# A change to a kernel

A Trainium2 kernel in Tile for eight cores. Each change is traced through the code before it is run; then its result is given, and at the end why.

## The inputs

From the reference program:

~~~python
kernel_name = 'mk_sandwich_d1_jaxref_r8_531cce'
~~~

The reference program's inputs, by name, type and shape, before any split over the cores:

~~~text
L0_attn_x: bfloat16 [4, 1024, 128]
L0_attn_wq: bfloat16 [128, 32]
L0_attn_bq: bfloat16 [32]
L0_attn_wqc: bfloat16 [32, 0]
L0_attn_bqc: bfloat16 [0]
L0_attn_wqr: bfloat16 [128, 128]
L0_attn_bqr: bfloat16 [128]
L0_attn_wkv: bfloat16 [128, 32]
L0_attn_bkv: bfloat16 [32]
L0_attn_wkr: bfloat16 [128, 128]
L0_attn_bkr: bfloat16 [128]
L0_attn_wkc: bfloat16 [32, 0]
L0_attn_bkc: bfloat16 [0]
L0_attn_wv: bfloat16 [32, 128]
L0_attn_bv: bfloat16 [128]
L0_attn_wo: bfloat16 [128, 128]
L0_attn_bo: bfloat16 [128]
L0_ffn_ln_scale: bfloat16 [128]
L0_ffn_ln_bias: bfloat16 [128]
L0_ffn_gate_w: bfloat16 [8, 128]
L0_ffn_Wg: bfloat16 [8, 128, 256]
L0_ffn_Wu: bfloat16 [8, 128, 256]
L0_ffn_Wd: bfloat16 [8, 256, 128]
L0_ffn_sWg: bfloat16 [128, 256]
L0_ffn_sWu: bfloat16 [128, 256]
L0_ffn_sWd: bfloat16 [256, 128]
~~~

## The kernel

This version passes the check below.

~~~python
import math
import numpy as np
import ml_dtypes
import concourse.bass as bass
import concourse.tile as tile
from concourse import mybir
F32 = mybir.dt.float32
BF16 = mybir.dt.bfloat16
ACT = mybir.ActivationFunctionType
ALU = mybir.AluOpType
NE = 8
SCALE = 1.0 / math.sqrt(8.0)
def input_shard_spec():
    return {"L0_attn_x": (("core_a", "core_b"), None, None)}
def _tables():
    inv = 1.0 / 10000.0 ** (np.arange(0, 128, 2, dtype=np.float32) / 128)
    ang = np.arange(1024, dtype=np.float32)[:, None] * inv[None, :]
    emb = np.concatenate([ang, ang], axis=-1)
    cos = np.cos(emb).T.astype(np.float32)
    sin = np.sin(emb).T.astype(np.float32)
    sin[:64] *= -1.0
    cs = np.stack([cos, sin], axis=1)
    own = cs.reshape(128, 2, 4, 2, 2, 64)
    csk = cs.reshape(128, 2, 4, 256)
    csm = np.stack([np.concatenate([csk, own[:, :, :, :, h, :].reshape(128, 2, 4, 128)], axis=3).transpose(0, 2, 1, 3)
                    for h in range(2)])
    i = np.arange(128)[:, None] % 64
    k = np.arange(128)[None, :]
    ml = np.stack([np.where((k - 64 * h >= 1) & (np.minimum(k - 64 * h - 1, 63) == i), -30000.0, 0.0) for h in range(2)])
    mr = (i >= np.arange(64)[None, :]).astype(np.float32)
    dm = np.concatenate([ml, np.stack([mr, mr])], axis=2)
    bf = ml_dtypes.bfloat16
    return csm.astype(bf), dm.astype(bf)
def kernel(tc, ins, outs):
    nc = tc.nc
    out = outs[0]
    g = {k: ins["L0_" + k] for k in (
        "attn_x", "attn_wqr", "attn_bqr", "attn_wkv", "attn_bkv", "attn_wkr", "attn_bkr",
        "attn_wv", "attn_bv", "attn_wo", "attn_bo", "ffn_ln_scale", "ffn_ln_bias",
        "ffn_gate_w", "ffn_Wg", "ffn_Wu", "ffn_Wd", "ffn_sWg", "ffn_sWu", "ffn_sWd")}
    x = g["attn_x"]
    csm_np, dm_np = _tables()
    csm_d = nc.inline_tensor(csm_np, name="csm_tab")
    dm_d = nc.inline_tensor(dm_np, name="dm_tab")
    idb_d = nc.inline_tensor(np.eye(128).astype(ml_dtypes.bfloat16), name="idb_tab")
    idf_d = nc.inline_tensor(np.eye(128).astype(np.float32), name="idf_tab")
    pm = np.zeros((128, 8), np.float32)
    for p in range(128):
        pm[p, (p // 8) % 8] = 1.0
    pm_d = nc.inline_tensor(np.repeat(pm[:, :, None], 128, axis=2).astype(ml_dtypes.bfloat16), name="pm_tab")
    half = nc.sync.partition_id() % 2
    half_pe = nc.tensor.partition_id() % 2
    from contextlib import ExitStack
    with ExitStack() as es:
        cst = es.enter_context(tc.sbuf_pool(name="cst", bufs=1))
        wrk = es.enter_context(tc.sbuf_pool(name="wrk", bufs=2))
        hpool = es.enter_context(tc.sbuf_pool(name="hp", bufs=4))
        ppool = es.enter_context(tc.sbuf_pool(name="pp", bufs=8))
        big = es.enter_context(tc.psum_pool(name="big", bufs=2))
        accp = es.enter_context(tc.psum_pool(name="accp", bufs=1))
        gup = es.enter_context(tc.psum_pool(name="gup", bufs=2))
        sml = es.enter_context(tc.psum_pool(name="sml", bufs=1))
        def T(shape, dt, name):
            return cst.tile(shape, dt, name=name)
        xk = T([128, 8, 128], BF16, "xk")
        xr = x[0].rearrange("(j p) e -> p j e", p=128)
        idb = T([128, 128], BF16, "idb")
        wk = T([128, 192], BF16, "wk")
        wq = T([128, 192], BF16, "wq")
        csm = T([128, 4, 2, 384], BF16, "csm")
        brow = T([128, 4, 192], BF16, "brow")
        oneb = T([128, 256], BF16, "oneb")
        rowb = T([10, 128], BF16, "rowb")
        wkv = T([128, 128], BF16, "wkv")
        wv = T([128, 128], BF16, "wv")
        xo = T([128, 4, 128], BF16, "xo")
        dm = T([128, 192], BF16, "dm")
        pmk = T([128, 8, 128], BF16, "pmk")
        idf = T([128, 128], F32, "idf")
        wob = T([128, 128], BF16, "wob")
        bo1 = T([1, 128], BF16, "bo1")
        vz = T([128, 8, 4, 160], BF16, "vz")
        epsc = T([128, 1], F32, "epsc")
        dum = T([128, 1], F32, "dum")
        nc.vector.memset(epsc[:], 1e-5)
        nc.vector.memset(oneb[:], 1.0)
        nc.gpsimd.memset(brow[:].bitcast(F32), 0.0)
        nc.gpsimd.memset(wkv[:], 0.0)
        nc.gpsimd.memset(wv[:], 0.0)
        dps = gup.tile([128, 512], F32, name="dps", tag="gu")
        for n in range(15):
            nc.tensor.matmul(dps[:, 0:256], lhsT=oneb[:, 0:128], rhs=oneb[:], start=True, stop=True)
        for j in range(8):
            nc.vector.memset(vz[:, j].bitcast(F32), 0.0)
        nc.sync.dma_start(out=xk[:, 0:2, :], in_=xr[:, 0:2, :])
        nc.scalar.activation(dum[:], epsc[:], ACT.Sqrt)
        nc.sync.dma_start(out=xk[:, 2:4, :], in_=xr[:, 2:4, :])
        nc.sync.dma_start(out=wk[:, 0:128], in_=g["attn_wkr"][:, :])
        nc.gpsimd.dma_start(out=brow[0:1, 0, 0:128], in_=g["attn_bkr"][:].unsqueeze(0))
        nc.gpsimd.dma_start(out=brow[0:1, 1, 0:128], in_=g["attn_bqr"][:].unsqueeze(0))
        nc.sync.dma_start(out=wq[:, 0:128], in_=g["attn_wqr"][:, :])
        nc.scalar.dma_start(out=xk[:, 4:8, :], in_=xr[:, 4:8, :])
        nc.scalar.dma_start(out=idb[:], in_=idb_d[:, :])
        nc.gpsimd.dma_start(out=brow[0:1, 2, 0:32], in_=g["attn_bkv"][:].unsqueeze(0))
        nc.gpsimd.dma_start(out=brow[0:1, 3, 0:128], in_=g["attn_bv"][:].unsqueeze(0))
        nc.sync.dma_start(out=csm[:, 0], in_=csm_d[bass.ds(half, 1), :, 0].squeeze(0))
        nc.scalar.dma_start(out=wkv[:, 0:32], in_=g["attn_wkv"][:, :])
        nc.sync.dma_start(out=csm[:, 1], in_=csm_d[bass.ds(half, 1), :, 1].squeeze(0))
        nc.sync.dma_start(out=wv[0:32, :], in_=g["attn_wv"][:, :])
        nc.sync.dma_start(out=pmk[:], in_=pm_d[:, :, :])
        nc.sync.dma_start(out=csm[:, 2:4], in_=csm_d[bass.ds(half, 1), :, 2:4].squeeze(0))
        nc.sync.dma_start(out=dm[:], in_=dm_d[bass.ds(half, 1), :, :].squeeze(0))
        nc.sync.dma_start(out=wob[:], in_=g["attn_wo"][:, :])
        nc.sync.dma_start(out=bo1[:], in_=g["attn_bo"][:].unsqueeze(0))
        nc.sync.dma_start(out=rowb[0:8, :], in_=g["ffn_gate_w"][:, :])
        nc.sync.dma_start(out=rowb[8:9, :], in_=g["ffn_ln_scale"][:].unsqueeze(0))
        nc.sync.dma_start(out=rowb[9:10, :], in_=g["ffn_ln_bias"][:].unsqueeze(0))
        xov = x[0].rearrange("(c a h r) e -> h a r c e", a=2, h=2, r=64)
        for a in range(2):
            nc.sync.dma_start(out=xo[64 * a:64 * a + 64, :, :], in_=xov[bass.ds(half, 1), a].squeeze(0))
        nc.sync.dma_start(out=idf[:], in_=idf_d[:, :])
        WG = T([128, 9, 256], BF16, "WG")
        WU = T([128, 9, 256], BF16, "WU")
        WD = T([128, 9, 2, 128], BF16, "WD")
        nc.sync.dma_start(out=WG[:, 8, :], in_=g["ffn_sWg"][:, :])
        nc.sync.dma_start(out=WU[:, 8, :], in_=g["ffn_sWu"][:, :])
        nc.sync.dma_start(out=WD[:, 8], in_=g["ffn_sWd"][:, :].rearrange("(i p) d -> p i d", p=128))
        nc.sync.dma_start(out=WG[:, 0:8, :], in_=g["ffn_Wg"].rearrange("n e i -> e n i"))
        nc.sync.dma_start(out=WU[:, 0:8, :], in_=g["ffn_Wu"].rearrange("n e i -> e n i"))
        for i in range(2):
            nc.sync.dma_start(out=WD[:, 0:8, i, :], in_=g["ffn_Wd"][:, 128 * i:128 * i + 128, :].rearrange("n p d -> p n d"))
        st = T([128, 8, 6], F32, "st")
        mv = T([128, 8, 2], F32, "mv")
        rs = T([128, 8], F32, "rs")
        sd = T([128, 8], F32, "sd")
        xn = T([128, 8, 128], BF16, "xn")
        xnT = T([128, 8, 128], BF16, "xnT")
        xnv = xnT[:].rearrange("p j (h r) -> p j h r", h=2)
        kq = T([128, 4, 384], BF16, "kq")
        qz = T([128, 8, 512], BF16, "qz")
        ckv = T([128, 1024], BF16, "ckv")
        gelus = []
        def st_stats(s):
            for j in (2 * s, 2 * s + 1):
                nc.vector.bn_stats(st[:, j, :], xk[:, j, :])
            for j in (2 * s, 2 * s + 1):
                nc.vector.bn_aggr(mv[:, j, :], st[:, j, :])
            sl = slice(2 * s, 2 * s + 2)
            nc.scalar.activation(sd[:, sl], mv[:, sl, 1], ACT.Sqrt, bias=epsc[:])
        def st_norm(s):
            sl = slice(2 * s, 2 * s + 2)
            nc.vector.reciprocal(rs[:, sl], sd[:, sl])
            tp = accp.tile([128, 2, 128], BF16, name="tp", tag="acc")
            for i in range(2):
                j = 2 * s + i
                nc.vector.tensor_scalar(xn[:, j, :], xk[:, j, :], mv[:, j, 0:1], rs[:, j:j + 1], ALU.subtract, ALU.mult)
                nc.tensor.transpose(tp[:, i, :], xn[:, j, :], idb[:])
            nc.scalar.copy(xnT[:, sl, :], tp[:])
        def st_mm(s):
            bb = gup.tile([128, 512], F32, name="bb", tag="gu")
            ab = big.tile([128, 2, 512], F32, name="ab", tag="big")
            cv = sml.tile([128, 256], F32, name="cv", tag="sml")
            for (dst, i) in ((bb, 1), (ab, 0)):
                for (w_, n, c0, wd, rhs) in ((wk, 0, 0, 256, xnT[:, 2 * s:2 * s + 2, :]),
                                             (wq, 1, 256, 128, xnv[:, 2 * s:2 * s + 2, bass.ds(half_pe, 1), :])):
                    o = dst[:, c0:c0 + wd] if i else dst[:, 0, c0:c0 + wd]
                    nc.tensor.matmul(o, lhsT=w_[:, 64 * i:64 * i + 128], rhs=rhs, start=True, stop=False)
                    nc.tensor.matmul(o, lhsT=brow[:, n, 64 * i:64 * i + 128], rhs=oneb[:, 0:wd], start=False, stop=True)
            bt = wrk.tile([128, 384], BF16, name="bt")
            t1 = wrk.tile([128, 384], BF16, name="t1")
            t2 = wrk.tile([128, 384], BF16, name="t2")
            nc.scalar.copy(bt[:], bb[:, 0:384])
            nc.gpsimd.tensor_tensor(t2[:], bt[:], csm[:, s, 1, :], ALU.mult)
            nc.vector.tensor_tensor(t1[:], ab[:, 0, 0:384], csm[:, s, 0, :], ALU.mult)
            nc.vector.tensor_add(t1[:], t1[:], t2[:])
            gelus.append(nc.scalar.activation(kq[:, s, :], t1[:], ACT.Gelu))
            nc.vector.tensor_tensor(qz[:, :, 128 * s:128 * s + 128], kq[:, s, 256:384].unsqueeze(1).to_broadcast([128, 8, 128]), pmk[:], ALU.mult)
            nc.tensor.matmul(cv[:], lhsT=wkv[:], rhs=xnT[:, 2 * s:2 * s + 2, :], start=True, stop=False)
            nc.tensor.matmul(cv[:], lhsT=brow[:, 2, 0:128], rhs=oneb[:], start=False, stop=True)
            gelus.append(nc.scalar.activation(ckv[:, 256 * s:256 * s + 256], cv[:], ACT.Gelu))
        def st_v(s):
            vv = accp.tile([128, 2, 128], F32, name="vv", tag="acc")
            for i in range(2):
                j = 2 * s + i
                nc.tensor.matmul(vv[:, i, :], lhsT=ckv[:, 128 * j:128 * j + 128], rhs=wv[:], start=True, stop=True)
            for i in range(2):
                j = 2 * s + i
                nc.scalar.copy(vz[:, j].rearrange("p r (m w) -> p r m w", w=40)[:, :, :, 0:8],
                               vv[:, i, :].rearrange("p (r m d) -> p r m d", r=4, m=4))
        nc.gpsimd.tensor_copy(wk[:, 128:192], wk[:, 0:64])
        nc.gpsimd.tensor_copy(brow[0:1, 0:2, 128:192], brow[0:1, 0:2, 0:64])
        nc.gpsimd.tensor_copy(wq[:, 128:192], wq[:, 0:64])
        st_stats(0)
        st_stats(1)
        st_norm(0)
        st_stats(2)
        st_mm(0)
        st_norm(1)
        st_stats(3)
        st_mm(1)
        st_norm(2)
        st_v(0)
        st_mm(2)
        st_norm(3)
        st_v(1)
        st_mm(3)
        st_v(2)
        st_v(3)
        em = T([128, 4, 32], BF16, "em")
        ones = T([128, 128], F32, "ones")
        mhalf = T([128, 8], F32, "mhalf")
        ebase = T([128, 8], F32, "ebase")
        mr8 = T([128, 4, 8], F32, "mr8")
        nc.gpsimd.memset(em[:], 0.0)
        for m in range(4):
            nc.gpsimd.memset(em[:, m, 8 * m:8 * m + 8], 1.0)
        nc.gpsimd.memset(ones[:], 1.0)
        nc.gpsimd.memset(mhalf[:], -0.5)
        nc.gpsimd.memset(ebase[:], math.e)
        nc.gpsimd.memset(mr8[:], 3.0e38)
        wst = T([128, 6], F32, "wst")
        wmv = T([128, 2], F32, "wmv")
        wo32 = T([128, 128], F32, "wo32")
        bo32 = T([1, 128], F32, "bo32")
        colb = T([128, 10], F32, "colb")
        gws = T([128, 8], F32, "gws")
        gwl = T([128, 8], F32, "gwl")
        gcb = T([128, 8], F32, "gcb")
        bst = T([1, 6], F32, "bst")
        bob = T([128, 128], F32, "bob")
        bmv = T([1, 2], F32, "bmv")
        bvc = T([128, 1], F32, "bvc")
        def consts():
            nc.vector.bn_stats(wst[:], wob[:])
            nc.vector.bn_aggr(wmv[:], wst[:])
            nc.vector.tensor_scalar(wo32[:], wob[:], wmv[:, 0:1], None, ALU.subtract)
            nc.vector.bn_stats(bst[:], bo1[:])
            nc.vector.bn_aggr(bmv[:], bst[:])
            nc.vector.tensor_scalar(bo32[:], bo1[:], bmv[:, 0:1], None, ALU.subtract)
            cb_ps = sml.tile([128, 10], BF16, name="cb_ps", tag="sml")
            nc.tensor.transpose(cb_ps[:], rowb[:], idb[0:10, 0:10])
            nc.vector.tensor_copy(colb[:], cb_ps[:])
            bc_ps = sml.tile([128, 1], F32, name="bc_ps", tag="sml")
            nc.tensor.matmul(bc_ps[:], lhsT=brow[:, 3, 0:128], rhs=oneb[:, 0:1], start=True, stop=True)
            nc.vector.tensor_copy(bvc[:], bc_ps[:])
            bw_ps = sml.tile([1, 128], F32, name="bw_ps", tag="sml")
            nc.tensor.matmul(bw_ps[:], lhsT=bvc[:], rhs=wo32[:], start=True, stop=True)
            nc.vector.tensor_add(bo32[:], bo32[:], bw_ps[:])
            bb_ps = sml.tile([128, 128], F32, name="bb_ps", tag="sml")
            nc.tensor.matmul(bb_ps[:], lhsT=ones[0:1, :], rhs=bo32[:], start=True, stop=True)
            nc.vector.tensor_copy(bob[:], bb_ps[:])
            nc.vector.tensor_scalar(gws[:], colb[:, 0:8], colb[:, 8:9], None, ALU.mult)
            nc.vector.tensor_scalar(gwl[:], colb[:, 0:8], colb[:, 9:10], None, ALU.mult)
            gc_ps = sml.tile([128, 8], F32, name="gc_ps", tag="sml")
            nc.tensor.matmul(gc_ps[:], lhsT=ones[:], rhs=gwl[:], start=True, stop=True)
            nc.vector.tensor_copy(gcb[:], gc_ps[:])
        yb = [T([128, 128], BF16, f"yb{c}") for c in range(4)]
        ev = [T([128, 8, 128], BF16, f"ev{c}") for c in range(4)]
        cc = es.enter_context(tc.collective(replica_groups=[list(range(8))], shared_outs=[e_[:] for e_ in ev], sems=4))
        ov = out.rearrange("b (c a h r) e -> c a h r b e", a=2, h=2, r=64)
        def share(c):
            inc = cc.remote_dma_broadcast_einops(ev[c][:], yb[c][:], remote_sem=cc.sems[c], repeat="R p f -> S p R f")
            cc.wait_inc(cc.sems[c], inc, acquire=[ev[c][:]])
            for a in range(2):
                for h in range(2):
                    eng = nc.scalar if c == 3 and a == 1 else nc.sync
                    eng.dma_start(out=ov[c, a, h], in_=ev[c][64 * a:64 * a + 64].rearrange("r (b h) e -> r h b e", h=2)[:, h])
        def groups_of(c):
            per_m = [[(m, j, 2 * c if j <= 2 * c else 2 * c + 1, 128 if j <= 2 * c else 64) for j in range(2 * c + 2)] for m in range(4)]
            if c == 0:
                gs = [per_m[0] + per_m[1], per_m[2] + per_m[3]]
            elif c == 1:
                gs = per_m
            elif c == 2:
                gs = []
                for h in range(2):
                    gs += [per_m[2 * h][0:4], per_m[2 * h + 1][0:4], per_m[2 * h][4:6] + per_m[2 * h + 1][4:6]]
            else:
                gs = []
                for m in range(4):
                    gs += [per_m[m][0:4], per_m[m][4:8]]
            res = []
            for gr in gs:
                o, lst = 0, []
                for (m, j, q0, w) in gr:
                    lst.append((m, j, q0, w, o))
                    o += w
                res.append((lst, o))
            return res
        def emit_scores(c, lst, W):
            Ps = []
            for rp in range(2):
                S = big.tile([128, 2, 512], F32, name="S", tag="big")
                P = ppool.tile([128, 2, 512], BF16, name="P")
                for (m, j, q0, w, off) in lst:
                    for i in range(2):
                        pe(nc.tensor.matmul(S[:, i, off:off + w],
                                            lhsT=kq[64 * i:64 * i + 64, j // 2, 128 * (j % 2):128 * (j % 2) + 128],
                                            rhs=qz[64 * i:64 * i + 64, 4 * rp + m, 64 * q0:64 * q0 + w], start=True, stop=(j < 2 * c),
                                            skip_group_check=True))
                    if j >= 2 * c:
                        for i in range(2):
                            pe(nc.tensor.matmul(S[:, i, off:off + 64], lhsT=dm[64 * i:64 * i + 64, 0:128], rhs=dm[64 * i:64 * i + 64, 128:192],
                                                start=False, stop=True, skip_group_check=True))
                exps.append(nc.scalar.activation(P[:, :, 0:W], S[:, :, 0:W], ACT.Exp, scale=SCALE))
                ei = exps[-1]
                if c == 0:
                    for gi_ in gelus:
                        tc.add_manual_dep(ei.ins, gi_.ins.name, mybir.DependencyInfo(mybir.DependencyClass.NoSync, mybir.DependencyReason.DATA),
                                          reason="table order")
                Ps.append(P)
                yield Ps
        accs, started = {}, {}
        last_pe = [None]
        exps = []
        NOSYNC = mybir.DependencyInfo(mybir.DependencyClass.NoSync, mybir.DependencyReason.DATA)
        pe_order = [True]
        def pe(inst):
            if pe_order[0]:
                if last_pe[0] is not None:
                    tc.add_manual_dep(inst.ins, last_pe[0].ins.name, NOSYNC, reason="PE order")
                last_pe[0] = inst
            return inst
        def emit_av(c, lst, Ps, last):
            if c not in accs:
                accs[c] = accp.tile([128, 2, 128], F32, name="acc", tag="acc")
                started[c] = [False] * 4
            acc = accs[c]
            for idx, (m, j, q0, w, off) in enumerate(lst):
                c0 = 64 * (q0 - 2 * c)
                for t in range(2):
                    for r in range(4):
                        lw = vz[:, j, r, 32 * m:32 * m + 32] if t == 0 else em[:, m, :]
                        pe(nc.tensor.matmul(acc[32 * r:32 * r + 32, t, c0:128], lhsT=lw, rhs=Ps[r % 2][:, r // 2, off:off + w],
                                            start=not started[c][r], stop=(last and idx == len(lst) - 1 and t == 1),
                                            skip_group_check=True))
                        started[c][r] = True
        def ln_stats(src, name):
            s6 = wrk.tile([128, 6], F32, name=name + "s6")
            m2 = wrk.tile([128, 2], F32, name=name + "m2")
            v = wrk.tile([128, 1], F32, name=name + "v")
            r_ = wrk.tile([128, 1], F32, name=name + "r")
            nc.vector.bn_stats(s6[:], src)
            nc.vector.bn_aggr(m2[:], s6[:])
            nc.vector.tensor_scalar(v[:], m2[:, 1:2], 1e-5, None, ALU.add)
            nc.gpsimd.tensor_tensor(r_[:], v[:], mhalf[:, 0:1], ALU.pow)
            return m2, r_
        fs = {}
        work = []
        finals = []
        def front(c, src, f):
            m2, r_ = ln_stats(src, "a")
            yield
            x1 = f["x1"] = wrk.tile([128, 128], F32, name="x1")
            nc.vector.scalar_tensor_tensor(x1[:], in0=src, scalar=r_[:], in1=xo[:, c, :], op0=ALU.mult, op1=ALU.add)
            m1, r1 = ln_stats(x1[:], "b")
            yield
            xf = f["xf"] = wrk.tile([128, 128], F32, name="xf")
            (nc.gpsimd if c < 3 else nc.vector).tensor_scalar(xf[:], x1[:], m1[:, 0:1], r1[:], ALU.subtract, ALU.mult)
            rv = wrk.tile([128, 1], F32, name="rv")
            r2 = f["r2"] = wrk.tile([128, 1], F32, name="r2")
            nc.gpsimd.tensor_tensor(rv[:], r1[:], r1[:], ALU.mult)
            nc.gpsimd.tensor_tensor(rv[:], rv[:], m1[:, 1:2], ALU.mult)
            nc.gpsimd.tensor_scalar(rv[:], rv[:], 1.0, 1e-5, ALU.mult, ALU.add)
            nc.gpsimd.tensor_tensor(r2[:], rv[:], mhalf[:, 0:1], ALU.pow)
            yield
        def project(oT):
            a_ps = sml.tile([128, 128], F32, name="a_ps", tag="sml")
            pe(nc.tensor.matmul(a_ps[:], lhsT=oT[:], rhs=wo32[:], start=True, stop=True))
            a_sb = wrk.tile([128, 128], F32, name="a_sb")
            nc.vector.tensor_add(a_sb[:], a_ps[:], bob[:])
            return a_sb
        def logits(c, f):
            lg = f["lg"] = wrk.tile([128, 8], F32, name="lg")
            t8 = f["t8"] = wrk.tile([128, 8], F32, name="t8")
            lg_ps = f["lg_ps"]
            nc.vector.scalar_tensor_tensor(lg[:], in0=lg_ps[:], scalar=f["r2"][:], in1=gcb[:], op0=ALU.mult, op1=ALU.add)
            nc.vector.max(t8[:], lg[:])
        def select(c, f):
            nsel = f["nsel"] = wrk.tile([128, 8], F32, name="nsel")
            nc.vector.tensor_copy(mr8[:, c, 0:2], f["t8"][:, 0:2])
            nc.vector.match_replace(out=nsel[:], in_to_replace=mr8[:, c, :], in_values=f["lg"][:], imm_value=3.0e38)
        def weights(f, ex, z):
            w = f["w"] = wrk.tile([128, 8], F32, name="w")
            s2 = wrk.tile([128, 1], F32, name="s2")
            nc.vector.scalar_tensor_tensor(w[:], in0=f["nsel"][:], scalar=3.0e38, in1=ex[:], op0=ALU.is_equal, op1=ALU.mult)
            nc.vector.reduce_sum(s2[:], w[:], axis=mybir.AxisListType.X)
            nc.vector.scalar_tensor_tensor(s2[:], in0=z[:], scalar=1e-5, in1=s2[:], op0=ALU.mult, op1=ALU.add)
            nc.vector.reciprocal(s2[:], s2[:])
            nc.vector.tensor_scalar(w[:], w[:], s2[:], None, ALU.mult)
        def chain(c, oa):
            f = fs[c] = {}
            rden = wrk.tile([128, 128], F32, name="rden")
            oT = wrk.tile([128, 128], F32, name="oT")
            nc.vector.reciprocal(rden[:, 0:64], oa[:, 1, 0:64])
            yield
            yield
            nc.vector.reciprocal(rden[:, 64:128], oa[:, 1, 64:128])
            nc.gpsimd.tensor_mul(oT[:], oa[:, 0, :], rden[:])
            yield
            yield
            yield
            yield
            yield
            a_sb = project(oT)
            fr = front(c, a_sb[:], f)
            next(fr)
            yield
            yield
            next(fr)
            yield
            yield
            next(fr)
            yield
            yield
            yield
            yield
            yield
            yield
            xfp = sml.tile([128, 128], F32, name="xfp", tag="sml")
            pe(nc.tensor.transpose(xfp[:], f["xf"][:], idf[:]))
            xfT = wrk.tile([128, 128], F32, name="xfT")
            xfb = f["xfb"] = wrk.tile([128, 128], BF16, name="xfb")
            nc.vector.tensor_copy(xfT[:], xfp[:])
            nc.vector.tensor_copy(xfb[:], xfT[:])
            yield
            work.extend((c, e) for e in (8, 0, 1, 2, 3, 4, 5, 6, 7))
            f["fo"] = [wrk.tile([128, 128], F32, name=f"fo{n}") for n in range(2)]
            f["used"] = [False, False]
            yield
            lg_ps = f["lg_ps"] = sml.tile([128, 8], F32, name="lg_ps", tag="sml")
            pe(nc.tensor.matmul(lg_ps[:], lhsT=xfT[:], rhs=gws[:], start=True, stop=True))
            logits(c, f)
            nmx = wrk.tile([128, 1], F32, name="nmx")
            nc.vector.tensor_scalar(nmx[:], f["t8"][:, 0:1], -1.0, None, ALU.mult)
            select(c, f)
            yield
            ex = wrk.tile([128, 8], F32, name="ex")
            z = wrk.tile([128, 1], F32, name="z")
            nc.scalar.activation(ex[:], f["lg"][:], ACT.Exp, bias=nmx[:], accum_out=z[:])
            yield
            yield
            yield
            weights(f, ex, z)
            yield
        def add_y(f, n, e, y):
            fo, used = f["fo"][n], f["used"]
            if e == 8:
                nc.vector.tensor_copy(fo[:], y)
            elif not used[n]:
                nc.vector.tensor_scalar(fo[:], y, f["w"][:, e:e + 1], None, ALU.mult)
            else:
                nc.vector.scalar_tensor_tensor(fo[:], in0=y, scalar=f["w"][:, e:e + 1], in1=fo[:], op0=ALU.mult, op1=ALU.add)
            used[n] = True
        def down(y, h_, e_):
            for i in range(2):
                pe(nc.tensor.matmul(y, lhsT=h_[:, 128 * i:128 * i + 128], rhs=WD[:, e_, i, :], start=(i == 0), stop=(i == 1)))
        def gate_up(o, c, e):
            for k_, W_ in ((0, WG), (1, WU)):
                for i in range(2):
                    pe(nc.tensor.matmul(o[:, 256 * k_ + 128 * i:256 * k_ + 128 * i + 128], lhsT=W_[:, e, 128 * i:128 * i + 128], rhs=fs[c]["xfb"][:],
                                        start=True, stop=True))
        def final(c):
            f = fs[c]
            fo = f["fo"][0]
            if f["used"][1]:
                nc.vector.tensor_add(fo[:], fo[:], f["fo"][1][:])
            m3, r3 = ln_stats(fo[:], "c")
            yield
            eng = nc.gpsimd if c < 3 else nc.vector
            eng.tensor_scalar(fo[:], fo[:], m3[:, 0:1], r3[:], ALU.subtract, ALU.mult)
            eng.tensor_add(yb[c][:], fo[:], f["x1"][:])
            share(c)
            yield
        tq, hq = [], []
        def unit_experts():
            new, y = None, None
            if work:
                c, e = work.pop(0)
                gu = gup.tile([128, 512], F32, name="gu", tag="gu")
                gate_up(gu, c, e)
                th = hpool.tile([128, 256], BF16, name="th")
                nc.scalar.activation(th[:], gu[:, 0:256], ACT.Tanh, scale=0.5)
                new = (c, e, gu, th)
            if hq:
                c2, e2, h2 = hq.pop(0)
                y = sml.tile([128, 128], F32, name="y1", tag="sml")
                down(y[:], h2, e2)
            if tq:
                product()
            if y is not None:
                add_y(fs[c2], 0, e2, y[:])
                if e2 == 7:
                    finals.append(final(c2))
            if new:
                tq.append(new)
        def product():
            c1, e1, gu1, th1 = tq.pop(0)
            h1 = hpool.tile([128, 256], BF16, name="h1")
            nc.vector.scalar_tensor_tensor(h1[:], in0=th1[:], scalar=1.0, in1=gu1[:, 0:256], op0=ALU.add, op1=ALU.mult)
            nc.vector.scalar_tensor_tensor(h1[:], in0=h1[:], scalar=0.5, in1=gu1[:, 256:512], op0=ALU.mult, op1=ALU.mult)
            hq.append((c1, e1, h1))
        def step(q):
            while q:
                try:
                    return next(q[0]) or 0
                except StopIteration:
                    q.pop(0)
            return 0
        sets = [(c, lst, W, gi == len(groups_of(c)) - 1) for c in range(4) for gi, (lst, W) in enumerate(groups_of(c))]
        consts()
        avq = []
        cq = []
        def flush_av(u):
            if avq and (u is None or avq[0][0] <= u):
                _, c, lst, Ps, last = avq.pop(0)
                emit_av(c, lst, Ps, last)
                if last and c < 3:
                    oa = wrk.tile([128, 2, 128], F32, name="oa")
                    nc.vector.tensor_copy(oa[:], accs[c][:])
                    cq.append(chain(c, oa))
        EN = mybir.EngineType
        u = 0
        for (c, lst, W, lastg) in sets:
            for rp, Ps in enumerate(emit_scores(c, lst, W)):
                flush_av(u)
                step(cq)
                step(cq)
                unit_experts()
                step(finals)
                u += 1
            h = (len(lst) + 1) // 2
            avq.append((u + 1, c, lst[:h], Ps, False))
            avq.append((u + 2, c, lst[h:], Ps, lastg))
        while avq:
            flush_av(None)
        while cq:
            step(cq)
        pe_order[0] = False
        with tc.manual_schedule(engines={EN.DVE, EN.PE, EN.Activation, EN.Pool}):
            def tail_experts(c, items, slots):
                f = fs[c]
                pairs = [items[i:i + 2] for i in range(0, len(items), 2)]
                ys = []
                slots = list(slots)
                def new_y():
                    slots.append(slots.pop(0))
                    pool_, tag_ = slots[-1]
                    return pool_.tile([128, 2, 128], F32, name="y", tag=tag_)
                def load(pair):
                    gu = big.tile([128, 2, 512], F32, name="gu2", tag="big")
                    for _ in range(dummies[0]):
                        nc.tensor.matmul(gu[:, 0, :], lhsT=qz[:, 0, 0:128], rhs=qz[:, 1, :], start=True, stop=True)
                    for n, e in enumerate(pair):
                        gate_up(gu[:, n], c, e)
                    th = hpool.tile([128, 2, 256], BF16, name="th2")
                    nc.scalar.activation(th[:, 0:len(pair)], gu[:, 0:len(pair), 0:256], ACT.Silu)
                    return pair, gu, th
                def sums():
                    for n, e, y in ys.pop(0):
                        add_y(f, n, e, y)
                nxt = load(pairs.pop(0)) if pairs else None
                yield
                mine = [h for h in hq if h[0] == c]
                if mine:
                    y = new_y()
                    for n, (_, e_, h_) in enumerate(mine):
                        down(y[:, n, :], h_, e_)
                    ys.append([(n, e_, y[:, n, :]) for n, (_, e_, h_) in enumerate(mine)])
                while nxt:
                    pair, gu, th = nxt
                    n2 = len(pair)
                    nxt = load(pairs.pop(0)) if pairs else None
                    h1 = hpool.tile([128, 2, 256], BF16, name="h2")
                    nc.vector.tensor_mul(h1[:, 0:n2], th[:, 0:n2], gu[:, 0:n2, 256:512])
                    y = new_y()
                    for n, e in enumerate(pair):
                        down(y[:, n, :], h1[:, n], e)
                    yield
                    while len(ys) == 1 and "w" not in f:
                        yield True
                    if ys:
                        sums()
                        yield
                    ys.append([(n, e, y[:, n, :]) for n, e in enumerate(pair)])
                while "w" not in f:
                    yield True
                while ys:
                    sums()
                yield from final(c)
            def tail_chain(c, warm):
                f = fs[c] = {}
                rden = wrk.tile([128, 128], F32, name="rden")
                oT = wrk.tile([128, 128], F32, name="oT")
                oa = accs[c]
                nc.vector.reciprocal(rden[:, 0:64], oa[:, 1, 0:64])
                nc.vector.reciprocal(rden[:, 64:128], oa[:, 1, 64:128])
                nc.vector.tensor_mul(oT[:], oa[:, 0, :], rden[:])
                warm(3)
                a_sb = project(oT)
                d = accp.tile([128, 512], F32, name="dps", tag="acc")
                def busy(n):
                    for _ in range(n):
                        nc.tensor.matmul(d[:], lhsT=qz[:, 0, 0:128], rhs=qz[:, 1, :], start=True, stop=True)
                busy(2)
                for _ in front(c, a_sb[:], f):
                    yield 1
                    busy(2)
                xfp = sml.tile([128, 128], F32, name="xfp", tag="sml")
                nc.tensor.transpose(xfp[:], f["xf"][:], idf[:])
                yield 1
                xfT = wrk.tile([128, 128], F32, name="xfT")
                xfb = f["xfb"] = wrk.tile([128, 128], BF16, name="xfb")
                nc.vector.tensor_copy(xfT[:], xfp[:])
                nc.scalar.copy(xfb[:], xfp[:])
                f["fo"] = [wrk.tile([128, 128], F32, name=f"fo{n}") for n in range(2)]
                f["used"] = [False, False]
                lg_ps = f["lg_ps"] = sml.tile([128, 8], F32, name="lg_ps", tag="sml")
                nc.tensor.matmul(lg_ps[:], lhsT=xfT[:], rhs=gws[:], start=True, stop=True)
                last = tail_experts(c, [8, 0, 1, 2, 3, 4, 5, 6, 7], [(accp, "acc"), (sml, "sml")])
                next(last)
                yield 1
                eq.insert(0, last)
                logits(c, f)
                ex = wrk.tile([128, 8], F32, name="ex")
                z = wrk.tile([128, 1], F32, name="z")
                nc.vector.tensor_scalar(ex[:], f["lg"][:], f["t8"][:, 0:1], None, ALU.subtract)
                nc.gpsimd.tensor_tensor(ex[:], ebase[:], ex[:], ALU.pow)
                select(c, f)
                yield 3
                nc.vector.reduce_sum(z[:], ex[:], axis=mybir.AxisListType.X)
                weights(f, ex, z)
                yield 0
            def warm(n):
                d = gup.tile([128, 512], F32, name="dps", tag="gu")
                for _ in range(n):
                    nc.tensor.matmul(d[:, 0:512], lhsT=qz[:, 0, 0:128], rhs=qz[:, 1, :], start=True, stop=True)
            left = [e for (c_, e) in work]
            while tq:
                product()
            dummies = [0]
            eq = finals + [tail_experts(2, left, [(gup, "gu"), (gup, "gu")])]
            def piece():
                for gen in list(eq):
                    try:
                        if not next(gen):
                            return gen
                    except StopIteration:
                        eq.remove(gen)
                return None
            next(eq[-1])
            for n in tail_chain(3, warm):
                for _ in range(n):
                    piece()
            dummies[0] = 0
            while eq:
                gen = piece()
                if len(eq) > 1 and gen is eq[0]:
                    eq.append(eq.pop(0))
~~~

## The check

Each version is built for the chip and then run in the instruction-level simulator with its race detector on. The run must end, and the outputs must be finite and agree with the reference within bounds. A version can fail by a data race, a semaphore race, a deadlock, NaN or inf, wrong values, a read of memory that it has not written, or a refusal by the build. The simulator fills memory that was never written with NaN and refuses most reads of bytes that still belong to an earlier tile. Tile gives a tile its slot at its first write; tiles of one tag take their slots in the order in which the code first writes them, while other ready work may be reordered; a deadlock over slots is found when the kernel is built.

## Change 1, to the kernel above

~~~diff
--- before.py
+++ after.py
@@ -140,6 +140,28 @@
         qz = T([128, 8, 512], BF16, "qz")
         ckv = T([128, 1024], BF16, "ckv")
         gelus = []
+        kqm = T([128, 384], BF16, "kqm")
+        flag = T([1, 1], mybir.dt.int32, "flag")
+        unsafe = T([128, 128], mybir.dt.uint32, "unsafe")
+        oTs = T([128, 4, 128], F32, "oTs")
+        nc.gpsimd.memset(unsafe[:], 0)
+        nc.gpsimd.memset(oTs[:], 0.0)
+        def bound():
+            nc.vector.tensor_tensor(kqm[:], kq[:, 0, :], kq[:, 1, :], ALU.max)
+            for s in (2, 3):
+                nc.vector.tensor_tensor(kqm[:], kqm[:], kq[:, s, :], ALU.max)
+            kqx = T([128, 2], F32, "kqx")
+            nc.vector.reduce_max(kqx[:, 0:1], kqm[:, 0:256], axis=mybir.AxisListType.X)
+            nc.vector.reduce_max(kqx[:, 1:2], kqm[:, 256:384], axis=mybir.AxisListType.X)
+            nc.vector.tensor_scalar(kqx[:], kqx[:], 0.25, None, ALU.max)
+            kqp = T([128, 1], BF16, "kqp")
+            nc.vector.tensor_tensor(kqp[:], kqx[:, 0:1], kqx[:, 1:2], ALU.mult)
+            bd = sml.tile([1, 16], F32, name="bd", tag="sml")
+            for i in range(2):
+                nc.tensor.matmul(bd[:, 8 * i:8 * i + 8], lhsT=kqp[64 * i:64 * i + 64, :], rhs=pmk[64 * i:64 * i + 64, :, 0], start=True, stop=True)
+            bmx = T([1, 1], F32, "bmx")
+            nc.vector.reduce_max(bmx[:], bd[:], axis=mybir.AxisListType.X)
+            nc.vector.tensor_scalar(flag[:], bmx[:], -1.0, None, ALU.is_gt)
         def st_stats(s):
             for j in (2 * s, 2 * s + 1):
                 nc.vector.bn_stats(st[:, j, :], xk[:, j, :])
@@ -388,6 +410,47 @@
             nc.vector.scalar_tensor_tensor(s2[:], in0=z[:], scalar=1e-5, in1=s2[:], op0=ALU.mult, op1=ALU.add)
             nc.vector.reciprocal(s2[:], s2[:])
             nc.vector.tensor_scalar(w[:], w[:], s2[:], None, ALU.mult)
+        def guarded():
+            neg = T([128, 256], F32, "neg")
+            msk = T([128, 2, 128], mybir.dt.uint32, "msk")
+            mps = gup.tile([128, 512], F32, name="mps", tag="gu")
+            nc.vector.memset(neg[:], -1.0e37)
+            nc.vector.memset(msk[0:64, 1, :], 1)
+            nc.vector.memset(msk[64:128, 0, :], 0)
+            for a in range(2):
+                nc.tensor.matmul(mps[64 * a:64 * a + 64, 0:128], lhsT=dm[64 * a:64 * a + 64, 128:192], rhs=dm[64 * a:64 * a + 64, 0:128], start=True, stop=True)
+                nc.vector.tensor_scalar(msk[64 * a:64 * a + 64, a, :], mps[64 * a:64 * a + 64, 0:128], -1.0, None, ALU.is_lt)
+            for c in range(4):
+                nk = 2 * c + 2
+                oa = sml.tile([128, 2, 128], F32, name="oa_s", tag="sml")
+                for m in range(4):
+                    for r in range(4):
+                        i, m8 = r // 2, 4 * (r % 2) + m
+                        S = big.tile([128, 1024], F32, name="S_s", tag="big")
+                        for s in range(c + 1):
+                            nc.tensor.matmul(S[:, 256 * s:256 * s + 256], lhsT=qz[64 * i:64 * i + 64, m8, 128 * c:128 * c + 128],
+                                             rhs=kq[64 * i:64 * i + 64, s, 0:256], start=True, stop=True)
+                        nc.vector.copy_predicated(S[:, 256 * c:256 * c + 256], msk[:].rearrange("p a k -> p (a k)"), neg[:])
+                        mx = wrk.tile([128, 1], F32, name="mx_s")
+                        nc.vector.reduce_max(mx[:], S[:, 0:128 * nk], axis=mybir.AxisListType.X)
+                        nc.vector.tensor_scalar(mx[:], mx[:], -SCALE, None, ALU.mult)
+                        Pq = wrk.tile([128, 1024], BF16, name="P_s")
+                        nc.scalar.activation(Pq[:, 0:128 * nk], S[:, 0:128 * nk], ACT.Exp, scale=SCALE, bias=mx[:])
+                        pt = gup.tile([128, 8, 128], BF16, name="pt_s", tag="gu")
+                        for j in range(nk):
+                            nc.tensor.transpose(pt[:, j, :], Pq[:, 128 * j:128 * j + 128], idb[:])
+                        Pk = wrk.tile([128, 8, 128], BF16, name="Pk_s")
+                        nc.scalar.copy(Pk[:, 0:nk], pt[:, 0:nk])
+                        for t in range(2):
+                            for j in range(nk):
+                                lw = vz[:, j, r, 32 * m:32 * m + 32] if t == 0 else em[:, m, :]
+                                nc.tensor.matmul(oa[32 * r:32 * r + 32, t, :], lhsT=lw, rhs=Pk[:, j, :], start=(m == 0 and t == 0 and j == 0),
+                                                 stop=(m == 3 and t == 1 and j == nk - 1), skip_group_check=True)
+                rd = wrk.tile([128, 128], F32, name="rd_s")
+                nc.vector.reciprocal(rd[:], oa[:, 1, :])
+                nc.vector.tensor_mul(oTs[:, c, :], oa[:, 0, :], rd[:])
+            nc.vector.memset(qz[:], 0.0)
+            nc.vector.memset(unsafe[:], 1)
         def chain(c, oa):
             f = fs[c] = {}
             rden = wrk.tile([128, 128], F32, name="rden")
@@ -398,6 +461,7 @@
             nc.vector.reciprocal(rden[:, 64:128], oa[:, 1, 64:128])
             nc.gpsimd.tensor_mul(oT[:], oa[:, 0, :], rden[:])
             yield
+            nc.vector.copy_predicated(oT[:], unsafe[:], oTs[:, c, :])
             yield
             yield
             yield
@@ -509,6 +573,7 @@
             return 0
         sets = [(c, lst, W, gi == len(groups_of(c)) - 1) for c in range(4) for gi, (lst, W) in enumerate(groups_of(c))]
         consts()
+        bound()
         avq = []
         cq = []
         def flush_av(u):
@@ -521,7 +586,12 @@
                     cq.append(chain(c, oa))
         EN = mybir.EngineType
         u = 0
-        for (c, lst, W, lastg) in sets:
+        for n_, (c, lst, W, lastg) in enumerate(sets):
+            if n_ == 2:
+                fl = nc.values_load(flag[0:1, 0:1], min_val=0, max_val=1, skip_runtime_bounds_check_because="a comparison writes 0 or 1")
+                with tc.If(fl == 1, preferred_fallthrough_block=False):
+                    guarded()
+                last_pe[0] = None
             for rp, Ps in enumerate(emit_scores(c, lst, W)):
                 flush_av(u)
                 step(cq)
@@ -596,6 +666,7 @@
                 nc.vector.reciprocal(rden[:, 0:64], oa[:, 1, 0:64])
                 nc.vector.reciprocal(rden[:, 64:128], oa[:, 1, 64:128])
                 nc.vector.tensor_mul(oT[:], oa[:, 0, :], rden[:])
+                nc.vector.copy_predicated(oT[:], unsafe[:], oTs[:, c, :])
                 warm(3)
                 a_sb = project(oT)
                 d = accp.tile([128, 512], F32, name="dps", tag="acc")
~~~

### Trace

1. The diff, in order.
   - Setup hunk: adds `kqm`, `flag`, `unsafe` and `oTs`, with two Pool memsets, and `bound()`, which uses a `sml` tile `bd` [1,16].
   - `guarded()`: adds `neg`, `msk`, `mps` (tag `gu`), `oa_s` (tag `sml`), `S_s` (tag `big`), `pt_s` (tag `gu`) and `wrk` tiles. It writes `oTs`, `qz` and `unsafe`.
   - `chain`: `copy_predicated` into `oT` after the Pool multiply.
   - `bound()` is called after `consts()`.
   - Set loop: before set 2, a load of `flag`, a `tc.If` around `guarded()`, and `last_pe[0] = None`.
   - `tail_chain`: the same `copy_predicated`.

2. Which branch runs? `kqx` is clamped to at least 0.25, so `kqp` is at least 0.0625. `pmk[:, :, 0]` is 0 or 1, so every sum in `bd` is positive. `nc.vector.tensor_scalar(flag[:], bmx[:], -1.0, None, ALU.is_gt)` therefore writes 1 and `guarded()` always runs. Its arithmetic has to be right; it cannot hide behind a skipped branch.

3. `bound()` reads `kq` slots 0 to 3, all written by the four `st_mm` calls above it. The three maxima cover all 384 columns, and the reduces split at 256. The reduces are maxima, so nothing accumulates in low precision. `bd` has two matmuls: partitions 0..63 write columns 0..7, partitions 64..127 write columns 8..15. Both are written before `reduce_max` over 16.

4. Do those two matmuls collide? Each has K=64, so they sit in row tiles 0 and 64, and both write partition 0 of the one `sml` bank. The Trainium skill's PSUM page says different row tiles must not write one bank at the same time, and that a collision in one bank and quadrant was measured at four or more fp32 columns. Here there are eight. The scores avoid it, because `S[:, i, ...]` gives each `i` its own bank. Same-queue issue does not serialize row tiles. This is a real chip hazard; whether the race detector treats it as one is not shown by the printed lines. In value terms a wrong sum hardly matters, since the threshold is -1. It stays open as a risk.

5. Mask in `guarded()`. Half a: `lhsT=dm[64a.., 128:192]` [64,64], `rhs=dm[64a.., 0:128]` gives [64 queries, 128 keys] at partitions 64a, about -30000 exactly where key > 64h + r. The two halves write different quadrants. `msk[64a.., a, :]` takes the comparison, `msk[0:64, 1]` is 1, and `msk[64:128, 0]` is 0. All four quarters are written before the read. Query positions are 256c + 128a + 64h + r, so a=0 sees none of tile 2c+1 and a=1 sees all of tile 2c. The mask is right.

6. Scores, first trip c=0, m=0, r=0: i=0, m8=0; `S` is [128 queries, 256 keys] at columns 0..255. The old path takes `Ps[r % 2][:, r // 2]` with slot `4 * rp + m`, which is the same i and m8. Middle, c=2: s=0..2 write columns 0..767; each 256-column piece stays inside a bank (0, 256, 512). Last, c=3: 1024 columns, two banks, the size of a `big` slot. `start=True` clears bits, not data, and each piece is a single matmul, so neighbours keep their values.

7. `copy_predicated` writes `S[:, 256c:256c+256]`: fp32 into PSUM, mask and `neg` [128,256] in SBUF, both starting at partition 0. The operands are legal for VectorE. Masked cells hold -1e37; the scale keeps them finite and Exp gives 0. Every row keeps at least its own key, so `mx` is a real score, the exponent is at most about 0, and no denominator can vanish.

8. Transposes: `pt_s` is bf16 [128,8,128] = 2048 bytes, one bank; the output dtype equals the input's. Only `0:nk` is written, copied and read, with `nk` = 2, 4, 6, 8. Nothing unwritten is touched.

9. Accumulation in `oa_s`: for each r, the start flag is at m=0, t=0, j=0. It clears quadrant r over the whole bank, so the first t=1 matmul overwrites its columns. Later m add. `vz[..., 32m:32m+32]` holds the head at offset 8m (40m - 32m), and `em` has ones at 8m..8m+7. Numerator and denominator line up with rows 32r + 8m + d, the layout of the old `acc`. `tensor_mul` has one PSUM input and `rd` in SBUF.

10. Could slots deadlock at the branch? After set 1, u=4 and one item of c=0 has been flushed (3 <= 3), so `accs[0]` is held in `accp` across the branch. `guarded()` never uses `accp`. No `gu` tile is pending because `work` is empty until a chain runs. `sml` holds only `bd` or the constants, each with its last reader already traced. The two `big` slots free after their Exps, which are before the branch. Inside, `oa_s` is one slot, each released by `tensor_mul` before the next c. `mps` ends before `pt_s` needs its slots.

11. After the branch, `nc.vector.memset(qz[:], 0.0)` leaves scores 0 for c=1..3, so P is 1 or, where masked, 0. Denominators stay positive. The c=0 scores were formed earlier from the true `qz`. Dummy matmuls on a zero `qz` write scratch tiles only.

12. Who reads `oTs` and when? `chain(0)` is appended when the last c=0 item is flushed, whose tag is 6, in set 3, after the branch. All chains and `tail_chain(3)` therefore see `unsafe`=1 and a full `oTs[:, c, :]`. In `chain`, the copy is traced after `nc.gpsimd.tensor_mul(oT[:], ...)` and before `project(oT)`, with tracked tiles. In the tail, DVE multiply, copy, then PE projection are all traced. `unsafe` and `oTs` also have memsets outside the branch, so no path reads unwritten bytes.

13. `last_pe[0] = None` drops PE order edges across the branch. Those edges are NoSync scheduling only, and the block is a discrete unit. The Gelu edges concern c=0 Exps, issued in sets 0 and 1, before it. SBUF growth is about 15 KiB over a kernel near 110 KiB.

14. Weighing. The guarded path computes the same softmax with a row maximum, into the same layout, and replaces every `oT`. The riskiest new access is the forced result itself, closed by the `copy_predicated` lines traced after `guarded()`. The one open fault is the `bd` pair of row tiles in one bank, a bank conflict that the chip could raise; it would be met early if the detector models it. Whether it does is undecided, and values are not affected. The forecast is a pass with that reservation.

Verdict before the run: it passes the check (chance of passing: 66 in 100).

### Result

The version failed with a data race.

~~~text
concourse.bass_interp.WorkerRaceCondition: Worker process crashed during simulation: 1 (exit code 1), 2 (exit code 1), 3 (exit code 1), 4 (exit code 1), 5 (exit code 1), 6 (exit code 1), 7 (exit code 1), 8 (exit code 1)
Worker 1 raised bass_rust.PsumBankConflict: PSUM bank conflict (core 0): PE WRITE(bd_453) and the earlier PE WRITE(bd_453) both use PSUM bank 7, partitions 0-31, and nothing orders them: the earlier instruction is PE instruction #241 and engine PE is only synchronized with PE instructions through #213. PSUM collision: two Tensor Engine matmuls from different row tiles (stationary operands at SBUF partitions 0 and 64, tiling mode 64x32) write the same PSUM bank quadrant (partitions 0-0 and 0-0) without ordering. The PE array runs different row tiles of one tiling mode concurrently; on trn2 this [cut]
Prior Instruction I-454 :  PE Matmult wait:S[DMAHW2_88]>=32 out=[dt.float32@bd_453_set:[[16, 1], [1, 8]]] in=[dt.bfloat16@pmk_134_set:[[1024, 64], [128, 8]], dt.bfloat16@kqp_451_set:[[1, 64], [1, 1]]] start_tensor_calc=True stop_tensor_calc=True tile_size=(64, 32) tile_position=(0, 0) ldweights=False  layer=timed_kernel
Current Instruction I-455 :  PE Matmult out=[dt.float32@bd_453_set+8:[[16, 1], [1, 8]]] in=[dt.bfloat16@pmk_134_set+65536:[[1024, 64], [128, 8]], dt.bfloat16@kqp_451_set+64:[[1, 64], [1, 1]]] start_tensor_calc=True stop_tensor_calc=True tile_size=(64, 32) tile_position=(64, 0) ldweights=False  update:S[PE_88]+=15 layer=timed_kernel
Prior Instruction Traceback:
File "kernel.py", line 576, in kernel
bound()
File "kernel.py", line 161, in bound
nc.tensor.matmul(bd[:, 8 * i:8 * i + 8], lhsT=kqp[64 * i:64 * i + 64, :], rhs=pmk[64 * i:64 * i + 64, :, 0], start=True, stop=True)
~~~

## Trying a fix

Step 4 found it: I-454 and I-455 are its K=64 matmuls, at tile positions (0, 0) and (64, 0), both writing partition 0 of `bd` in bank 7. One K=128 matmul over a half-masked `pmz` yields the same 16 sums.

~~~diff
--- before.py
+++ after.py
@@ -157,7 +157,10 @@
             kqp = T([128, 1], BF16, "kqp")
             nc.vector.tensor_tensor(kqp[:], kqx[:, 0:1], kqx[:, 1:2], ALU.mult)
+            pmz = T([128, 16], BF16, "pmz")
+            nc.vector.memset(pmz[:], 0.0)
+            for i in range(2):
+                nc.vector.tensor_copy(pmz[64 * i:64 * i + 64, 8 * i:8 * i + 8], pmk[64 * i:64 * i + 64, :, 0])
             bd = sml.tile([1, 16], F32, name="bd", tag="sml")
-            for i in range(2):
-                nc.tensor.matmul(bd[:, 8 * i:8 * i + 8], lhsT=kqp[64 * i:64 * i + 64, :], rhs=pmk[64 * i:64 * i + 64, :, 0], start=True, stop=True)
+            nc.tensor.matmul(bd[:], lhsT=kqp[:], rhs=pmz[:], start=True, stop=True)
             bmx = T([1, 1], F32, "bmx")
             nc.vector.reduce_max(bmx[:], bd[:], axis=mybir.AxisListType.X)
~~~

One matmul spans all 128 rows, so no second row tile writes bank 7. Zeros in `pmz` keep each half's eight sums apart, and every one stays positive. The `mps` pair writes different quadrants, with a VectorE read traced between. The patch adds 32 bytes per partition and no PSUM tile. The first run stopped before `guarded()`, so a fault in the branch or in the joins after it may still show. Chance of passing: 77 in 100.

The patched version passed the check.

The pass confirms that one 128-row matmul into `bd` satisfies the check; the patched version was not run on a chip. The patch cures the fault, because one instruction in one row tile replaces two. It keeps the whole change and all 16 sums. `guarded()` now ran as well, and the check reported nothing against it.

## Why change 1 failed

The Trainium skill's PSUM page decides it: software must order writes from different row tiles to one bank. Tile adds nothing beyond queue order between two TensorE accesses to one bank of one tile when no other engine's access is traced between them. Before the change every matmul or transpose into a tile of tag `sml` took operands that start at partition 0, so no such tile was written from two row tiles, and the scores gave each half its own bank. A chip is exposed too: the skill reports error 1004 at this width.

The trace in hindsight. Step 4 found the exact pair and the rule, then left it open: "whether the race detector treats it as one is not shown by the printed lines". Step 14 turned that into a pass. The check names its race detector, and step 4 had itself called the pair a real chip hazard, so the rule should have decided. Step 14 also called the forced result, closed by the `copy_predicated` lines, the riskiest new access, while the one fault still open was the `bd` pair. Step 4's remark that values hardly matter was no defence: the race is reported on the access.

`guarded()` also issues row tiles. Step 5 rightly put the two `mps` halves in different quadrants, and the comparison that reads the first half is traced before the second matmul. `S_s` takes `i = r // 2`, so the row tile changes between r=1 and r=2 and again at the next m, but consecutive `big` tiles lie in different slots, and a slot is reused only after its Exp. Step 6 did not ask this, though the answer is safe.

To carry over. When a matmul is split over partition halves of its operands, check that the halves' outputs lie in different PSUM banks or quadrants, or that a wait or an explicit drain orders the second write after the first. Two row tiles of one tiling mode writing one bank and quadrant with only queue order between them are a fault, even at disjoint columns.
